# A change to a kernel

A Trainium2 kernel in raw Bass. Each change is traced through the code before it is run; then its result is given, and at the end why.

## The inputs

From the reference program:

~~~python
kernel_name = 'mk_gnn_preln_d4_gnn_r16_82a6d6'
~~~

The reference program's inputs, by name, type and shape:

~~~text
x: float32 [6250, 256]
src: int32 [106250]
dst: int32 [106250]
edge_attr_10: float32 [106250, 10]
edge_attr_4: float32 [106250, 4]
edge_weight: float32 [106250]
node_vec1: float32 [6250, 1]
L0_gnn_W_li0: float32 [64, 64]
L0_gnn_W_li1: float32 [64, 64]
L0_gnn_W_lm0: float32 [64, 64]
L0_gnn_W_lm1: float32 [64, 64]
L0_gnn_W_mlp1: float32 [10, 100]
L0_gnn_W_mlp2: float32 [100, 256]
L0_gnn_W_lo0: float32 [128, 64]
L0_gnn_W_lo1: float32 [128, 64]
L1_gnn_W: float32 [4, 256, 64]
L1_gnn_att: float32 [4, 128]
L2_gnn_w_nbr: float32 [256, 256]
L2_gnn_w_own: float32 [256, 256]
L2_gnn_bias: float32 [256]
L3_gnn_Wq: float32 [256, 256]
L3_gnn_bq: float32 [256]
L3_gnn_Wk: float32 [256, 256]
L3_gnn_bk: float32 [256]
L3_gnn_Wv: float32 [256, 256]
L3_gnn_bv: float32 [256]
L3_gnn_Wo: float32 [256, 256]
L3_gnn_bo: float32 [256]
L3_gnn_W1: float32 [256, 512]
L3_gnn_b1: float32 [512]
L3_gnn_W2: float32 [512, 256]
L3_gnn_b2: float32 [256]
L3_gnn_bn1_g: float32 [256]
L3_gnn_bn1_b: float32 [256]
L3_gnn_bn2_g: float32 [256]
L3_gnn_bn2_b: float32 [256]
~~~

## The kernel

This version passes the check below. Parts that the changes do not touch are left out, as marked.

~~~python
import math
import numpy as np
N = 6250
D = 256
E = 106250
P = 128
NT = 2 * math.ceil(N / P / 2)
NP = NT * P
FULL, REST = N // P, N % P
ET = math.ceil(E / P)
EPAD = ET * P
U, U2 = 8, 16
LAG = 3
K = U2 * math.ceil((ET + math.ceil(N / P) - 1) / U2)
KB = math.ceil(K / P)
KP = KB * P
NOWHERE = 16383
BIG = 1.0e38
EPS = 1e-5
# ... lines 20 to 25 stand in the diff
    from contextlib import ExitStack
    F32, I32, BF16 = mybir.dt.float32, mybir.dt.int32, mybir.dt.bfloat16
    ALU = mybir.AluOpType
    ACT = mybir.ActivationFunctionType
    AX = mybir.AxisListType
    ds = bass.ds
    def dram(name, shape, dt=F32):
        return nc.dram_tensor(name, shape, dt).ap()
    stages = []
    class Stage(ExitStack):
        def __init__(self):
            super().__init__()
            stages.append(self)
            self.tag = f"_{len(stages)}"
            self.sems = []
        def sb(self, name, shape, dt=F32):
            return self.enter_context(nc.sbuf_tensor(name + self.tag, list(shape), dt))
# ... lines 43 to 49 left out
        def sem(self, name):
            handle = nc.alloc_semaphore(name + self.tag)
            self.sems.append(handle)
            return handle
        def __exit__(self, *exc):
            if self.sems and exc[0] is None:
                nc.clear_and_free_semaphores(self.sems)
                nc.all_engine_barrier(sem_only=True)
            return super().__exit__(*exc)
    def chain(eng, sem, base=0):
        count = [0]
        def link(ins):
            count[0] += 1
            ins.then_inc(sem, 1)
            eng.wait_ge(sem, base + count[0])
        return link
    dst_pad, src_pad, w_pad = dram("dst_pad", [EPAD], I32), dram("src_pad", [EPAD], I32), dram("w_pad", [EPAD])
# ... lines 67 to 73 stand in the diff
    top = Stage()
    with top:
        ident = top.sb("ident", [P, P])
        iota = top.sb("iota", [P, P])
        ones = top.sb("ones", [P, P])
        relS = top.sb("relS", [P, KP])
        wS = top.sb("wS", [P, KP])
        srcI = top.sb("srcI", [P, KP], I32)
        nodeR = top.sb("nodeR", [1, KP + LAG], I32)
        nodeA = top.sb("nodeA", [1, KP], I32)
        score3 = top.sb("score3", [P, NT, H3])
        cnt = top.sb("cnt", [P, NT])
        dis = top.sb("dis", [P, NT])
        AHEAD = -1
        def pipelined(eng, count, unroll, peel, *parts):
# ... lines 89 to 115 left out
        def gather_indices(act, u, ahead, ib, s_ib, s_cons, s_gt):
            def fetch(k, j):
                nc.scalar.activation(ib[:, j:j + 4], srcI[:, ds(k, 4)], ACT.Copy).then_inc(s_ib, 1)
# ... lines 119 to 127 left out
        def gather_rows(pool, u, G, ib, gate, rows, s_ib, s_g, s_gt):
            pool.memset(gate[:, :], 1.0).then_inc(s_gt, 1)
            pool.wait_ge(s_gt, 1)
            def do(k, j):
# ... lines 132 to 135 left out
                pool.indirect_dma_start(G[j][:, :], None, rows,
# ... lines 137 to 140 left out
        def step_nodes(eng, u):
# ... lines 142 to 144 left out
            def load(k, j):
                if j == 0:
                    _, values = nc.values_load_multi_w_load_instructions(
                        nodeR[0:1, ds(k, u)], engines=[eng.engine], min_val=0, max_val=NT - 1,
                        skip_runtime_bounds_check_because="the setup clamps every step's node to the node tiles")
                    at.update((q, v) for q, v in enumerate(values))
            return load, node
        def adder(dve, acc, pM, R, s_m, s_acc, node):
            def do(k, j):
                dve.wait_ge(s_m, k + 1)
                freed(dve, s_acc, k)
                at = tile(acc, node(k, j))
                nc.vector.tensor_tensor(at, at, pM[j % R][:, :], ALU.add).then_inc(s_acc, 1)
            return do
        def edge_attention(H, tab, acc, W, node_sc, slope, zero_to, loops):
            C, C4, R, NB = 32, 8, 3, 2
            NC, TAIL = math.ceil(K / C), K - C * (math.ceil(K / C) - 1)
            GR, ROW = H // 4, D + H
# ... lines 163 to 169 stand in the diff
                thr = se.sb("thr", [P, 3, KP + 1])
                relj = se.sb("relj", [P, NC])
                brk = [se.sb(f"brk{j}", [P, V + 1]) for j in range(2)]
                far = [se.sb(f"far{j}", [P, 4, P]) for j in range(2)]
                xs, gK, e, f, m = (se.sb(n, [P, V]) for n in ("xs", "gK", "e", "f", "m"))
                self_s, dK = (se.sb("self_s", [P, V]), se.sb("dK", [P, V])) if loops else (None, None)
                u = gK if loops else e
                TA, TB, CF, CB, cF, cB = (se.sb(n, [P, GR, 32]) for n in ("TA", "TB", "CF", "CB", "cF", "cB"))
                rF = [se.sb(f"rF{j}", [P, GR, 33]) for j in range(2)]
                rL = se.sb("rL", [P, GR, 33])
                dr, r, Rk, Lh, fS = se.sb("dr", [P, GR]), se.sb("r", [P, GR]), se.sb("Rk", [P, H]), se.sb("Lh", [P, P]), se.sb("fS", [P, H])
                pT = [se.ps(f"pT{j}", [P, 4, P]) for j in range(2)]
                pD = se.ps("pD", [P, C, H])
                pX = se.ps("pX", [P, 2 * V if loops else V])
                pF = se.ps("pF", [P, P + H])
                pI = pF[:, H:H + P]
                pM = [se.ps(f"pM{j}", [P, W]) for j in range(R)]
                s_ib, s_one, s_tt, s_tc, s_d, s_xs, s_ds, s_t, s_kc, s_dr, s_er, s_df, s_ex, s_st = (
                    se.sem(n) for n in ("s_ib", "s_one", "s_tt", "s_tc", "s_d", "s_xs", "s_ds", "s_t", "s_kc", "s_dr", "s_er", "s_df", "s_ex", "s_st"))
                s_R, s_f, s_bt, s_al, s_msg, s_m, s_acc, s_rs, s_v, s_z, s_rows, s_i = (
                    se.sem(n) for n in ("s_R", "s_f", "s_bt", "s_al", "s_msg", "s_m", "s_acc", "s_rs", "s_v", "s_z", "s_rows", "s_i"))
# ... lines 191 to 194 left out
                def over_chunks(eng, do):
                    for a_ in range(NC + 1):
                        do(a_, a_ % 2, C if a_ < NC - 1 else TAIL if a_ < NC else 0, 0 if a_ == 0 else TAIL if a_ == NC else C)
                def uses(c, par):
                    return (c - par) // 2 + 1
                with nc.Block() as block:
                    @block.gpsimd
                    def _(pool):
                        pool.memset(gate[:, :], 1.0).then_inc(s_i, 1)
                        pool.wait_ge(s_i, 1)
                        def gather(a_, par, n_a, n_b):
                            for q in range(n_a // 4):
                                if q == 0:
                                    pool.wait_ge(s_ib, a_ + 1)
                                freed(pool, s_m, C * a_ - 2 * C + 4 * q + 4)
                                w = par * C4 + q
                                pool.tensor_tensor(gate[0:1, w:w + 1], gate[0:1, 3 * C4:3 * C4 + 1], gate[0:1, 3 * C4:3 * C4 + 1], ALU.mult).then_inc(s_i, 1)
                                for j in range(4 * q, 4 * q + 4):
# ... lines 213 to 219 stand in the diff
                    @block.sync
                    def _(sp):
                        sp.dma_start(thr[:, :, :], rows[0:3, :].rearrange("(a r) k -> a r k", a=1).broadcast_to([P, 3, KP + 1])).then_inc(s_rows, 16)
                        with nc.allow_non_contiguous_dma(reason="28 chunk entries"):
                            sp.dma_start(relj[:, :], rows[3:4, 0:KP:C].broadcast_to([P, NC])).then_inc(s_rows, 16)
                        def masks(a_, par, n_a, n_b):
                            if n_a == 0:
                                return
                            freed(sp, s_al, a_ - 1)
                            for h in range(4):
                                of = rec[ds(C * a_, C), :, :]
                                for g in range(GR):
                                    sp.dma_start(brk[par][h * C:(h + 1) * C, g * P:(g + 1) * P], of[:, 0, :]).then_inc(s_rec[par], 16)
                                sp.dma_start(far[par][h * C:(h + 1) * C, :, :], of[:, 1:5, :]).then_inc(s_rec[par], 16)
                        over_chunks(sp, masks)
                    @block.vector
                    def _(dve):
                        at = {}
                        def mark(a_, par, q):
                            freed(dve, s_m, C * a_ - 2 * C + 4 * q + 4)
                            nc.vector.tensor_tensor(one[:, par * C + 4 * q:par * C + 4 * q + 4, :],
                                                    pI.unsqueeze(1).broadcast_to([P, 4, P]),
                                                    relS[:, ds(C * a_ + 4 * q, 4)].unsqueeze(2).broadcast_to([P, 4, P]),
                                                    ALU.is_equal).then_inc(s_one, 1)
                        def nodes_of(b_, z):
                            _, values = nc.values_load_multi_w_load_instructions(
                                nodeA[0:1, ds(C * b_ + 16 * z, 16)], engines=[dve.engine], min_val=0, max_val=NT - 1,
                                skip_runtime_bounds_check_because="the setup clamps every step's node to the node tiles")
                            at.update((16 * z + i, v) for i, v in enumerate(values))
                        def scores(b_, par, n):
# ... lines 250 to 252 left out
                            for g in range(GR):
                                ins = nc.vector.tensor_tensor(xs[:, g * P:(g + 1) * P].rearrange("p (h k) -> p k h", h=4)[:, 0:n, :],
                                                              pD[:, 0:n, 4 * g:4 * g + 4],
                                                              G[:, par * C:par * C + n, D + 4 * g:D + 4 * g + 4], ALU.add)
                            ins.then_inc(s_xs, 1)
                        def maxima(b_, par):
# ... lines 259 to 261 left out
                            k0 = C * b_
# ... lines 263 to 279 left out
                            for g in range(GR):
                                nc.vector.tensor_tensor_scan(rF[par][:, g, 1:33], thr[:, 1, ds(k0, 32)], TA[:, g, :],
                                                             rF[par][:, g, 0:1], ALU.add, ALU.max)
                                ins = nc.vector.tensor_tensor_scan(rL[:, g, 0:32][:, ::-1], thr[:, 2, ds(k0 * -1 + (KP - 32), 32)], TB[:, g, ::-1],
# ... lines 284 to 286 left out
                            nc.vector.tensor_tensor(CF[:, :, :], rF[par][:, :, 0:32], thr[:, 0:1, ds(k0, 32)].broadcast_to([P, GR, 32]), ALU.add)
                            link(nc.vector.tensor_tensor(CB[:, :, :], rL[:, :, 1:33], thr[:, 0:1, ds(k0 + 1, 32)].broadcast_to([P, GR, 32]), ALU.add))
# ... lines 289 to 301 left out
                        def factors(b_, par):
# ... lines 303 to 305 left out
                            nc.vector.tensor_scalar(Lh[:, :], iota[:, :], relj[:, ds(b_, 1)], None, ALU.is_equal).then_inc(s_R, 1)
# ... lines 307 to 310 left out
                        def rescale(b_):
# ... lines 312 to 314 left out
                            freed(dve, s_acc, C * b_)
                            row = acc[:, ds(at[0], 1), :]
                            z = row[:, :, 0:D].rearrange("p a (h c) -> p (a h) c", h=H)
                            nc.vector.tensor_tensor(z, z, fS[:, :].unsqueeze(2).broadcast_to([P, H, D // H]), ALU.mult).then_inc(s_rs, 1)
                            d = row[:, :, D:W].rearrange("p a (w h) -> p (a w) h", h=H)
                            nc.vector.tensor_tensor(d, d, fS[:, :].unsqueeze(1).broadcast_to([P, W // H - D // H, H]), ALU.mult).then_inc(s_rs, 1)
                        def weigh(b_, par, x, g):
# ... lines 322 to 324 left out
                            z = G[:, par * C + 2 * x:par * C + 2 * x + 2, 4 * g * F:4 * (g + 1) * F].rearrange("p s (h c) -> p s h c", h=4)
# ... lines 326 to 329 left out
                        def add(b_, j):
                            k = C * b_ + j
                            dve.wait_ge(s_m, k + 1)
# ... lines 333 to 336 left out
                            nc.vector.tensor_tensor(to, to, pM[j % R][:, :], ALU.add).then_inc(s_acc, 1)
# ... lines 338 to 372 left out
                    def _(act):
                        def fetch(c, par):
                            nc.scalar.activation(ib[:, par * C:(par + 1) * C], srcI[:, ds(C * c, C)], ACT.Copy).then_inc(s_ib, 1)
# ... lines 376 to 382 left out
                        def chunk(a_, par, n_a, n_b):
# ... lines 384 to 403 left out
                            if n_b:
# ... lines 405 to 412 left out
                                for g in range(GR):
                                    for w in range(2 if loops else 1):
                                        ins = nc.scalar.activation(G[:, (1 - par) * C:(1 - par) * C + n_b, D + w * H + 4 * g:D + w * H + 4 * g + 4],
# ... lines 416 to 426 left out
                    def _(pe):
                        at = {}
                        def nodes_of(a_, z):
                            _, values = nc.values_load_multi_w_load_instructions(
                                nodeA[0:1, ds(C * a_ + 16 * z, 16)], engines=[pe.engine], min_val=0, max_val=NT - 1,
                                skip_runtime_bounds_check_because="the setup clamps every step's node to the node tiles")
                            at.update((16 * z + i, v) for i, v in enumerate(values))
                        def turn(a_, par, q, of=range(4)):
                            x = C4 * a_ + q
                            for j in of:
                                if j == 0:
                                    pe.wait_ge(s_one, x + 1)
                                    freed(pe, s_tc, x - 1)
                                ins = nc.tensor.transpose(pT[q % 2][:, j, :], one[:, par * C + 4 * q + j, :], ident[:, :])
                                if j == 3:
                                    ins.then_inc(s_tt, 1)
                        def pick(a_, par, q, of=range(4)):
                            for j in of:
                                if j == 0:
                                    pe.wait_ge(s_tc, C4 * a_ + q + 1)
                                ins = nc.tensor.matmul(pD[:, 4 * q + j, :], oneT[q % 2][:, j, :], tile(node_sc, at[4 * q + j]), start=True, stop=True)
                                if j == 3:
                                    ins.then_inc(s_d, 1)
                        def scatter(b_, par, j):
                            k = C * b_ + j
# ... lines 452 to 458 stand in the diff
                                pe.wait_ge(s_xs, b_ + 1)
                                freed(pe, s_al, b_)
                                for g in range(GR):
                                    ins = nc.tensor.transpose(pX[:, g * P:(g + 1) * P], xs[:, g * P:(g + 1) * P], ident[:, :])
                                if loops:
                                    pe.wait_ge(s_ds, b_ + 1)
                                    for g in range(GR):
                                        ins = nc.tensor.transpose(pX[:, V + g * P:V + (g + 1) * P], self_s[:, g * P:(g + 1) * P], ident[:, :])
                                ins.then_inc(s_t, 1)
                            if n_a:
                                nodes_of(a_, 0)
                                turn(a_, par, 0)
                                for q in range(min(3, mq)):
                                    if q < 2:
                                        turn(a_, par, q + 1)
# ... lines 474 to 496 left out
        def edge_sum(u, rows, acc, hT, w_own):
            with Stage() as se:
                G = [se.sb(f"G{j}", [P, D]) for j in range(u)]
                ib, gate = se.sb("ib", [P, u], I32), se.sb("gate", [1, 5])
                R = 4
                one = [se.sb(f"one{j}", [P, P]) for j in range(R)]
                pM = [se.ps(f"pM{j}", [P, D]) for j in range(R)]
# ... lines 504 to 511 left out
                s_ib, s_gt, s_one, s_m, s_acc = (se.sem(n) for n in ("s_ib", "s_gt", "s_one", "s_m", "s_acc"))
                s_g = [se.sem(f"s_g{j}") for j in range(u)]
                with nc.Block() as block:
                    @block.gpsimd
                    def _(pool):
                        gather_rows(pool, u, G, ib, gate, rows, s_ib, s_g, s_gt)
                    @block.scalar
                    def _(act):
                        steps(act, u, (0, gather_indices(act, u, u // 2, ib, s_ib, s_m, s_gt)))
                    @block.vector
                    def _(dve):
                        load, node = step_nodes(dve, u)
                        def mark(k, j):
                            freed(dve, s_m, k - R + 1)
                            nc.vector.tensor_scalar(one[j % R][:, :], iota[:, :], relS[:, ds(k, 1)], wS[:, ds(k, 1)],
                                                    ALU.is_equal, ALU.mult).then_inc(s_one, 1)
                        def add(k, j):
                            dve.wait_ge(s_m, k + 1)
                            freed(dve, s_acc, added(k) - 1)
                            at = tile(acc, node(k, j))
                            nc.vector.tensor_tensor(at, at, pM[j % R][:, :], ALU.add).then_inc(s_acc, 1)
# ... lines 533 to 542 left out
                    def _(pe):
                        pe.wait_ge(s_w, 16)
                        def scatter(k, j):
                            pe.wait_ge(s_one, k + 1)
                            gathered(pe, u, s_g, k, j)
                            freed(pe, s_acc, added(k - R))
                            nc.tensor.matmul(pM[j % R][:, :], one[j % R][:, :], G[j][:, :], start=True, stop=True).then_inc(s_m, 1)
# ... lines 550 to 610 left out
        def newton_rsqrt(link, r, v, t):
            link(nc.vector.tensor_tensor(t, r, r, ALU.mult))
            link(nc.vector.tensor_tensor(t, t, v, ALU.mult))
            link(nc.vector.tensor_scalar(t, t, -0.5, 1.5, ALU.mult, ALU.add))
            link(nc.vector.tensor_tensor(r, r, t, ALU.mult))
        def tile(t, n):
            return t[:, ds(n, 1), :].rearrange("p a c -> p (a c)")
        AH, GT = 8, 5
        def node_stage(layer, x_sb, rstd, shift, wide, load, biases, act_end, dve_end, store, ready=None, RW=D, keep=None,
                       landed=None, finish=None, saved=None):
            with Stage() as st:
                y = [st.sb(f"y{j}", [P, D]) for j in range(2)]
                yT = [st.sb(f"yT{j}", [P, D]) for j in range(2)]
                ready = ready or {}
                w_sb = [ready[q] if q in ready else st.sb(f"w_sb{q}", [P, 2, w]) for q, w in enumerate(wide)]
# ... lines 626 to 632 stand in the diff
                bn, expo = st.sb("bn", [P, NT, 6]), st.sb("expo", [P, GT])
                mean, dif, ve = st.sb("mean", [P, NT]), st.sb("dif", [P, NT]), st.sb("ve", [P, NT])
                s_bn, s_ln, s_sh, s_sv = (st.sem(n) for n in ("s_bn", "s_ln", "s_sh", "s_sv"))
                if finish is not None:
                    finish.begin(st)
                loads = []
                n_st = len(store)
                def turned_rows(n, j):
                    return yT[j][:, :] if keep is None else tile(keep, n)
                with nc.Block() as block:
                    @block.sync
                    def _(sp):
                        if finish is not None:
                            for n in range(finish.R - 2):
                                finish.load(sp, n)
                        for dst, src in load(w_sb, b_sb):
                            loads.append(sp.dma_start(dst, src).then_inc(s_w, 16))
                        def out_rows(n, j):
                            sp.wait_ge(s_ae, n + 1)
                            sp.wait_ge(s_de, n + 1)
                            for dst, src in store:
# ... lines 654 to 659 stand in the diff
                        if saved is not None:
                            sp.wait_ge(s_sv, 16)
# ... lines 662 to 667 stand in the diff
                            pool.wait_ge(s_bn, GT * g + GT)
                            link(pool.tensor_tensor(mean[:, at], bn[:, at, 1], bn[:, at, 4], ALU.add))
                            link(pool.tensor_tensor(dif[:, at], bn[:, at, 1], bn[:, at, 4], ALU.subtract))
                            link(pool.tensor_tensor(ve[:, at], bn[:, at, 2], bn[:, at, 5], ALU.add))
                            link(pool.tensor_tensor(dif[:, at], dif[:, at], dif[:, at], ALU.mult))
                            link(pool.tensor_scalar(ve[:, at], ve[:, at], 1 / D, EPS, ALU.mult, ALU.add))
                            link(pool.tensor_scalar(dif[:, at], dif[:, at], 0.25, None, ALU.mult))
                            link(pool.tensor_tensor(ve[:, at], ve[:, at], dif[:, at], ALU.add))
                            link(pool.tensor_tensor(rstd[:, at], ve[:, at], expo[:, :], ALU.pow))
                            link(pool.tensor_tensor(dif[:, at], rstd[:, at], rstd[:, at], ALU.mult))
                            link(pool.tensor_tensor(dif[:, at], dif[:, at], ve[:, at], ALU.mult))
                            link(pool.tensor_scalar(dif[:, at], dif[:, at], -0.5, 1.5, ALU.mult, ALU.add))
                            link(pool.tensor_tensor(rstd[:, at], rstd[:, at], dif[:, at], ALU.mult))
                            link(pool.tensor_scalar(mean[:, at], mean[:, at], -0.5, None, ALU.mult))
                            pool.tensor_tensor(shift[:, at], mean[:, at], rstd[:, at], ALU.mult).then_inc(s_sh, 1)
# ... lines 683 to 688 left out
                    def _(act):
                        if saved is not None:
                            act.dma_start(*saved).then_inc(s_sv, 16)
                        def norm(n, j):
# ... lines 693 to 695 left out
                            nc.scalar.activation(y[j][:, :], tile(x_sb, n), ACT.Relu, bias=shift[:, ds(n, 1)],
                                                 scale=rstd[:, ds(n, 1)]).then_inc(s_y, 1)
                        def end(n, j):
                            act.wait_ge(s_o, n + 1)
                            freed(act, s_st[j], 8 * n_st * (n - j))
                            act_end(act, n, j, pO[j], row[j], aux[j]).then_inc(s_ae, 1)
                        tiles(act, (0, norm), (2, end), whole=True)
                    @block.vector
                    def _(dve):
                        def statistics(n):
                            if finish is not None:
                                finish.ready(dve, n)
                            if landed is not None and n % (NT // 5) == 0:
                                dve.wait_ge(landed[n // (NT // 5)], 16)
# ... lines 710 to 715 left out
                        def end(n, j):
                            dve.wait_ge(s_o, n + 1)
                            freed(dve, s_st[j], 8 * n_st * (n - j))
                            dve_end(dve, n, j, pO[j], row[j], aux[j], s_ae, b_sb).then_inc(s_de, 1)
# ... lines 720 to 731 left out
                    def _(pe):
# ... lines 733 to 739 left out
                        def multiply(n, j):
# ... lines 741 to 743 left out
                            for q, w in enumerate(wide):
# ... lines 745 to 749 left out
        with Stage() as st0:
# ... lines 751 to 755 left out
            with Stage() as st:
                x_sb = st.sb("x_in", [P, NT, D])
                rstd, shift = st.sb("rstd0", [P, NT]), st.sb("shift0", [P, NT])
                with Stage() as sx:
# ... lines 760 to 788 left out
                    s_const, s_zero, s_pad, s_first, s_row, s_ts = (sx.sem(n) for n in ("s_const", "s_zero", "s_pad", "s_first", "s_row", "s_ts"))
# ... lines 790 to 798 left out
                    with nc.Block() as block:
                        @block.sync
                        def _(sp):
                            with nc.allow_non_contiguous_dma(reason="one dst of each edge tile"):
                                sp.dma_start(first[0:1, 0:FT], a["dst"][0:FT * P].rearrange("(a t p) -> a t p", a=1, p=P)[:, :, 0]).then_inc(s_first, 16)
                                sp.dma_start(first[0:1, FT:ET], a["dst"][FT * P:FT * P + 1].rearrange("(a t) -> a t", a=1)).then_inc(s_first, 16)
                            for dst, src, w in ((dst_pad, a["dst"], 1), (src_pad, a["src"], 1), (w_pad, a["edge_weight"], 1),
                                                (a4_pad, a["edge_attr_4"].rearrange("e c -> (e c)"), 4),
                                                (a10_pad, a["edge_attr_10"].rearrange("e c -> (e c)"), NBAS)):
                                sp.dma_start(dst[0:E * w].rearrange("(a b) -> a b", a=50 * w),
                                             src.rearrange("(a b) -> a b", a=50 * w)).then_inc(s_pad, 16)
                            sp.wait_ge(s_zero, 3)
                            sp.dma_start(dst_pad[E:EPAD].rearrange("(a b) -> a b", a=1), padi[0:1, 0, 0:EPAD - E]).then_inc(s_pad, 16)
                            sp.dma_start(src_pad[E:EPAD].rearrange("(a b) -> a b", a=1), padi[0:1, 1, 0:EPAD - E]).then_inc(s_pad, 16)
                            sp.dma_start(w_pad[E:EPAD].rearrange("(a b) -> a b", a=1), zf[0:1, 0:EPAD - E]).then_inc(s_pad, 16)
                            sp.dma_start(a4_pad[4 * E:4 * EPAD].rearrange("(a b) -> a b", a=4), zf[0:4, 0:EPAD - E]).then_inc(s_pad, 16)
                            sp.dma_start(a10_pad[NBAS * E:NBAS * EPAD].rearrange("(a b) -> a b", a=NBAS), zf[0:NBAS, 0:EPAD - E]).then_inc(s_pad, 16)
# ... lines 816 to 818 left out
                            for f, w1 in enumerate(("L0_gnn_W_li1", "L0_gnn_W_lm1")):
# ... lines 820 to 831 left out
                            for f, w0 in enumerate(("L0_gnn_W_li0", "L0_gnn_W_lm0")):
# ... lines 833 to 849 left out
                            for r, row in enumerate((join, rowA, rowB, hit)):
                                sp.dma_start(rows[r:r + 1, :], row[0:1, :]).then_inc(s_rec, 16)
# ... lines 852 to 858 left out
                        def _(pool):
# ... lines 860 to 870 left out
                            pool.wait_ge(s_pad, 160)
                            for to, of, s in ((gdst, dst_pad, s_gd), (gsrc, src_pad, s_gs), (gw, w_pad, s_gw)):
                                for b in range(KB):
                                    pool.indirect_dma_start(to[:, b, :], None, rows_of(of),
                                                            bass.IndirectOffsetOnAxis(ap=tki[:, b:b + 1], axis=0)).then_inc(s, 16)
                            for b in range(KB):
                                if b > 1:
                                    pool.wait_ge(s_tr, 3 * KB + 4 * (b - 1))
                                pool.indirect_dma_start(g4[b % 2][:, :], None, rows_of(a4_pad),
# ... lines 880 to 882 left out
                                pool.indirect_dma_start(g10[b % 2][:, :], None, rows_of(a10_pad),
                                                        bass.IndirectOffsetOnAxis(ap=tki[:, b:b + 1], axis=0)).then_inc(s_g10[b % 2], 16)
                        @block.vector
                        def _(dve):
# ... lines 887 to 920 left out
                            for q, src in enumerate((dstK[:, :, 0], dstK[:, :, P - 1], relK[:, :, 0])):
# ... lines 922 to 961 left out
                            for q, row in enumerate((rowA, rowB, hit)):
                                dve.wait_ge(s_cr, q + 1)
                                for b in range(0, KB, 3):
                                    ins = nc.vector.tensor_copy(row[0:1, b * P:min(b + 3, KB) * P], pX[b // 3][0:1, 0:(min(b + 3, KB) - b) * P])
# ... lines 966 to 978 left out
                            for row in (rowA, rowB, hit):
                                nc.vector.memset(row[0:1, KP:KP + 1], -BIG)
# ... lines 981 to 1094 left out
                def act_end(act, n, j, pO, row, aux):
                    return nc.scalar.activation(row[:, :], pO[0][:, 0:D], ACT.Copy, scale=sc_f[:, ds(n, 1)])
                def dve_end(dve, n, j, pO, row, aux, s_ae, b):
                    xt = tile(x_sb, n)
                    nc.vector.scalar_tensor_tensor(aux[:, 0:MUL], pO[1][:, 0:MUL], sc_m[:, ds(n, 1)], xt[:, 0:MUL],
                                                   ALU.mult, ALU.add)
                    return nc.vector.scalar_tensor_tensor(
                        aux[:, MUL:D].rearrange("p (k m) -> p m k", m=3), pO[1][:, MUL:D].rearrange("p (m k) -> p m k", m=3),
                        sc_m[:, ds(n, 1)], xt[:, MUL:D].rearrange("p (k m) -> p m k", m=3), ALU.mult, ALU.add)
                node_stage(0, x_sb, rstd, shift, [D, D],
                           lambda w, b: [(w[q][:, :, :], wbig[:, q * D:(q + 1) * D].rearrange("(c p) n -> p c n", p=P)) for q in range(2)],
                           [0, 0], act_end, dve_end,
                           [(lambda n: table[0][ds(n * P, P), :], lambda row, aux: row[:, :]),
                            (lambda n: base0[ds(n * P, P), :], lambda row, aux: aux[:, :])])
            with Stage() as st:
                acc = st.sb("acc0", [P, NT, 2 * D])
                with Stage() as se:
                    NQ, GS, NZ = K // 4, 8, 3
                    G = se.sb("G", [P, GS, D])
# ... lines 1114 to 1117 left out
                    one = [se.sb(f"one{j}", [P, 4, P]) for j in range(2)]
# ... lines 1119 to 1122 left out
                    pM = [se.ps(f"pM{j}", [P, 2 * D]) for j in range(2)]
                    pI = se.ps("pI", [P, P])
                    s_w, s_z, s_c, s_i, s_y, s_v, s_p = (se.sem(n) for n in ("s_w", "s_z", "s_c", "s_i", "s_y", "s_v", "s_p"))
                    s_h, s_hs, s_e, s_one, s_m, s_acc = (se.sem(n) for n in ("s_h", "s_hs", "s_e", "s_one", "s_m", "s_acc"))
# ... lines 1127 to 1139 left out
                    with nc.Block() as block:
                        @block.sync
                        def _(sp):
                            sp.dma_start(w1[:, :], a["L0_gnn_W_mlp1"]).then_inc(s_w, 16)
                            for q, c in enumerate((0, 1, 3, 2)):
# ... lines 1145 to 1154 left out
                        def _(pool):
                            for k in range(K):
                                freed(pool, s_y, k - GS + 1)
                                pool.indirect_dma_start(G[:, k % GS, :], None, table[0],
                                                        bass.IndirectOffsetOnAxis(ap=srcI[:, k:k + 1], axis=0)).then_inc(s_g[k % GS], 16)
                        @block.scalar
                        def _(act):
# ... lines 1162 to 1166 left out
                            def vectors(q, s):
                                if 0 <= q < NQ:
                                    k = 4 * q + s
                                    act.wait_ge(s_g[k % GS], 16 * (k // GS) + 16)
                                    freed(act, s_m, k - 4 * NZ + 1)
                                    if s == 0:
                                        freed(act, s_v, 2 * q - 2)
                                    g = G[:, k % GS, :].rearrange("p (b c) -> p b c", c=MUL)
# ... lines 1175 to 1189 left out
                        def _(dve):
# ... lines 1191 to 1201 left out
                            def mark(q):
                                if 0 <= q < NQ:
                                    freed(dve, s_m, 4 * q - 4)
                                    nc.vector.tensor_tensor(one[q % 2][:, :, :], pI[:, :].unsqueeze(1).broadcast_to([P, 4, P]),
# ... lines 1206 to 1223 left out
                            def add(q, s):
                                k = 4 * q + s
                                if 0 <= q < NQ:
                                    if k % 16 == 0:
                                        _, values = nc.values_load_multi_w_load_instructions(
                                            nodeA[0:1, ds(k, 16)], engines=[dve.engine], min_val=0, max_val=NT - 1,
                                            skip_runtime_bounds_check_because="the setup clamps every step's node to the node tiles")
                                        at.update(enumerate(values))
                                    if k % 2 == 0 and k // 2 in s_clear:
                                        dve.wait_ge(s_clear[k // 2], 16)
                                    dve.wait_ge(s_m, k + 1)
                                    freed(dve, s_acc, k)
                                    to = tile(acc, at[k % 16])
                                    nc.vector.tensor_tensor(to, to, pM[k % 2][:, :], ALU.add).then_inc(s_acc, 1)
# ... lines 1238 to 1249 left out
                        def _(pe):
# ... lines 1251 to 1263 left out
                            def scatter(q, s):
                                if 0 <= q < NQ:
# ... lines 1266 to 1270 left out
                                    nc.tensor.matmul(pM[k % 2][:, :], one[q % 2][:, s, :], z_of(q)[:, s, :, :], start=True, stop=True).then_inc(s_m, 1)
# ... lines 1272 to 1277 left out
                with Stage() as se:
# ... lines 1279 to 1288 left out
                    with nc.Block() as block:
                        @block.sync
                        def _(sp):
# ... lines 1292 to 1294 left out
                            def base_rows(n, j):
                                freed(sp, s_x, n - 1)
                                sp.dma_start(bs[j][:, :], base0[ds(n * P, P), :]).then_inc(s_b[j], 16)
                            tiles(sp, (0, base_rows))
                        @block.scalar
                        def _(act):
                            def scaled(n, j):
                                freed(act, s_t, n - 1)
                                nc.scalar.activation(ms[j][:, :, :].rearrange("p (c h) k -> p h c k", h=2),
                                                     tile(acc, n).rearrange("p (h c k) -> p h c k", h=2, k=MUL), ACT.Copy,
                                                     scale=sc_o[:, ds(n, 1)]).then_inc(s_ms, 1)
                            def out_rows(n, j):
                                act.wait_ge(s_x, n + 1)
                                act.dma_start(x1[ds(n * P, P), :], xo[j][:, :]).then_inc(s_st[j], 16)
# ... lines 1309 to 1345 left out
        with Stage() as s12:
            acc = s12.sb("acc1", [P, NT, D + H1])
            x_sb = acc[:, :, 0:D]
            with Stage() as st1:
                F1 = D // H1
                sc_d = st1.sb("sc_d", [P, NT, H1])
                with Stage() as st:
                    x_in = st.sb("x_in1", [P, NT, D])
                    s_x1 = [st.sem(f"s_x1_{q}") for q in range(5)]
                    wz = st.sb("wz", [P, 2, D])
                    wa = st.sb("wa", [P, 2, 2 * H1])
                    att = st.sb("att", [P, H1, 2 * F1])
                    wp = st.sb("wp", [P, 2, D])
                    s_w, s_c = st.sem("s_w"), st.sem("s_c")
                    with nc.Block() as block:
                        @block.sync
                        def _(sp):
                            for h in range(H1):
                                sp.dma_start(wz[:, :, h * F1:(h + 1) * F1], a["L1_gnn_W"][h].rearrange("(c p) f -> p c f", p=P)).then_inc(s_w, 16)
                            sp.dma_start(att[:, :, :].rearrange("p h f -> p (h f)"),
                                         a["L1_gnn_att"].rearrange("(a h) f -> a (h f)", a=1).broadcast_to([P, H1 * 2 * F1])).then_inc(s_w, 16)
                            for q in range(5):
                                some = slice(q * NT // 5, (q + 1) * NT // 5)
                                sp.dma_start(x_in[:, some, :], x1.rearrange("(t p) c -> p t c", p=P)[:, some, :]).then_inc(s_x1[q], 16)
                        @block.vector
                        def _(dve):
                            dve.wait_ge(s_w, 16 * (H1 + 1))
                            link = chain(dve, s_c)
                            for half in range(2):
                                for c in range(2):
                                    link(nc.vector.tensor_tensor(wp[:, c, :].rearrange("p (h f) -> p h f", h=H1),
                                                                 wz[:, c, :].rearrange("p (h f) -> p h f", h=H1),
                                                                 att[:, :, half * F1:(half + 1) * F1], ALU.mult))
                                    link(nc.vector.tensor_reduce(wa[:, c, half * H1:(half + 1) * H1],
                                                                 wp[:, c, :].rearrange("p (h f) -> p h f", h=H1), AX.X, ALU.add))
                    def act_end(act, n, j, pO, row, aux):
                        return nc.scalar.activation(row[:, 0:D], pO[0][:, :], ACT.Copy)
                    def dve_end(dve, n, j, pO, row, aux, s_ae, b):
                        nc.vector.tensor_copy(row[:, D:D + H1], pO[1][:, 0:H1])
                        return nc.vector.tensor_copy(tile(sc_d, n), pO[1][:, H1:2 * H1])
                    node_stage(1, x_in, rstd, shift, [D, 2 * H1], lambda w, b: [], [0, 0], act_end, dve_end,
                               [(lambda n: table[1][ds(n * P, P), :], lambda row, aux: row[:, :])], ready={0: wz, 1: wa}, RW=D + H1, landed=s_x1)
                edge_attention(H1, table[1], acc, D + H1, sc_d, 0.01, -1000.0, False)
            class Layer1End:
                R = 20
                def begin(self, st):
                    self.xr = [st.sb(f"xr{j}", [P, D]) for j in range(self.R)]
                    self.den = st.sb("den", [P, NT, H1])
                    self.s_xr = [st.sem(f"s_xr{j}") for j in range(self.R)]
                    self.s_over, self.s_plus, self.s_den = st.sem("s_over"), st.sem("s_plus"), st.sem("s_den")
                def load(self, sp, n):
                    freed(sp, self.s_plus, n - self.R + 1)
                    sp.dma_start(self.xr[n % self.R][:, :], x1[n * P:(n + 1) * P, :]).then_inc(self.s_xr[n % self.R], 16)
                def prepare(self, dve):
                    link = chain(dve, self.s_den)
                    link(nc.vector.tensor_scalar(self.den[:, :, :], acc[:, :, D:D + H1], 1e-30, None, ALU.max))
                    link(nc.vector.reciprocal(self.den[:, :, :], self.den[:, :, :]))
                def first(self, n):
                    heads = acc[:, n, 0:D].rearrange("p (h f) -> p h f", h=H1)
                    nc.vector.tensor_tensor(heads, heads, self.den[:, n, :].unsqueeze(2).broadcast_to([P, H1, F1]), ALU.mult).then_inc(self.s_over, 1)
                def second(self, pool, n):
                    pool.wait_ge(self.s_over, n + 1)
                    pool.wait_ge(self.s_xr[n % self.R], n // self.R * 16 + 16)
                    pool.tensor_tensor(acc[:, n, 0:D], acc[:, n, 0:D], self.xr[n % self.R][:, :], ALU.add).then_inc(self.s_plus, 1)
                def ready(self, dve, n):
                    dve.wait_ge(self.s_plus, n + 1)
            def act_end(act, n, j, pO, row, aux):
                return nc.scalar.activation(row[:, :], pO[0][:, :], ACT.Copy)
            def dve_end(dve, n, j, pO, row, aux, s_ae, b):
                return nc.vector.tensor_tensor(tile(x_sb, n), tile(x_sb, n), b[1][:, :], ALU.add)
            with Stage() as st2:
                hT = st2.sb("hT2", [P, NT, D])
                node_stage(2, x_sb, rstd, shift, [D],
                           lambda w, b: [(w[0][:, :, :], a["L2_gnn_w_nbr"].rearrange("(c p) n -> p c n", p=P)),
                                         (b[1][:, :], a["L2_gnn_bias"].rearrange("(a n) -> a n", a=1).broadcast_to([P, D]))],
                           [0, D], act_end, dve_end, [(lambda n: table[2][ds(n * P, P), :], lambda row, aux: row[:, :])], keep=hT, finish=Layer1End())
                edge_sum(U2, table[2], x_sb, hT, a["L2_gnn_w_own"])
            F3 = D // H3
            with Stage() as st:
                qk = [st.sb(f"qk{j}", [P, 2 * D]) for j in range(2)]
                s_l = st.sem("s_l")
                def act_end(act, n, j, pO, row, aux):
                    act.wait_ge(s_l, 3 * n + 3)
                    return nc.scalar.activation(tile(score3, n), row[:, D:D + H3], ACT.Copy)
                def dve_end(dve, n, j, pO, row, aux, s_ae, b):
                    nc.vector.tensor_tensor(qk[j][:, :], pO[0][:, :], b[0][:, :], ALU.add).then_inc(s_l, 1)
                    dve.wait_ge(s_l, 3 * n + 1)
                    nc.vector.scalar_tensor_tensor(aux[:, :], qk[j][:, 0:D], 1 / math.sqrt(F3), qk[j][:, D:2 * D], ALU.mult, ALU.mult).then_inc(s_l, 1)
                    dve.wait_ge(s_l, 3 * n + 2)
                    nc.vector.tensor_reduce(row[:, D:D + H3], aux[:, :].rearrange("p (h c) -> p h c", h=H3), AX.X, ALU.add).then_inc(s_l, 1)
                    return nc.vector.tensor_tensor(row[:, 0:D], pO[1][:, :], b[1][:, :], ALU.add)
                def qkv(w, b):
                    for q, (name, o) in enumerate((("q", 0), ("k", D), ("v", 0))):
                        yield w[q // 2][:, :, o:o + D], a[f"L3_gnn_W{name}"].rearrange("(c p) n -> p c n", p=P)
                        yield b[q // 2][:, o:o + D], a[f"L3_gnn_b{name}"].rearrange("(a n) -> a n", a=1).broadcast_to([P, D])
                node_stage(3, x_sb, rstd, shift, [2 * D, D], qkv, [2 * D, D], act_end, dve_end,
                           [(lambda n: table[3][ds(n * P, P), :], lambda row, aux: row[:, :])], RW=D + H3,
                           saved=(x3.rearrange("(t p) c -> p t c", p=P), x_sb))
        with Stage() as st3:
            acc = st3.sb("acc3", [P, NT, D + 2 * H3])
            edge_attention(H3, table[3], acc, D + 2 * H3, score3, 0.2, None, True)
            x_sb = st3.sb("x_sb", [P, NT, D])
            rsg, brow = st3.sb("rsg", [P, D]), st3.sb("brow", [P, D])
            part, last = st3.sb("part", [P, D]), st3.sb("last", [P, D])
            def summing(dve, s_r, s_ps):
                def do(n, j):
                    if type(n) is int and n >= FULL:
                        return
                    dve.wait_ge(s_r, n + 1)
                    dve.wait_ge(s_ps, n + 1)
                    nc.vector.tensor_tensor(part[:, :], part[:, :], tile(acc[:, :, 0:D], n), ALU.add).then_inc(s_ps, 1)
                return do
            with Stage() as st:
                own, den = st.sb("own", [P, NT, H3]), st.sb("den", [P, NT, H3])
                alone = st.sb("alone", [P, NT])
                wo = st.sb("wo", [P, 2, D])
# ... lines 1462 to 1471 left out
                with nc.Block() as block:
                    @block.sync
                    def _(sp):
# ... lines 1475 to 1479 left out
                        def own_rows(n, j):
                            freed(sp, s_t, n - 3)
                            sp.dma_start(v[j][:, :], table[3][ds(n * P, P), 0:D]).then_inc(s_v[j], 16)
                        tiles4(sp, (0, own_rows))
                    @block.vector
                    def _(dve):
# ... lines 1486 to 1488 left out
                        link(nc.vector.tensor_tensor(own[:, :, :], acc[:, :, D + H3:D + 2 * H3],
                                                     alone[:, :].unsqueeze(2).broadcast_to([P, NT, H3]), ALU.add))
                        link(nc.vector.tensor_tensor(den[:, :, :], own[:, :, :], acc[:, :, D:D + H3], ALU.add))
                        link(nc.vector.reciprocal(den[:, :, :], den[:, :, :]))
                        heads = lambda t: t.rearrange("p (h c) -> p h c", h=H3)
                        wide = lambda t, n: t[:, ds(n, 1), :].rearrange("p a h -> p h a").broadcast_to([P, H3, F3])
# ... lines 1495 to 1511 left out
                    def _(act):
                        act.wait_ge(s_x, 80)
                        def norm(n, j):
                            freed(act, s_r, n - 3)
                            nc.scalar.activation(y[j][:, :], tile(x_sb, n), ACT.Relu, bias=shift[:, ds(n, 1)],
                                                 scale=rstd[:, ds(n, 1)]).then_inc(s_y, 1)
# ... lines 1518 to 1622 left out
            with Stage() as st:
                CH = NT // 5
                s_m, s_x, s_out = st.sem("s_m"), [st.sem(f"s_x{q}") for q in range(5)], st.sem("s_out")
                some = lambda t, q: t[:, q * CH:(q + 1) * CH, 0:D]
                with nc.Block() as block:
                    @block.vector
                    def _(dve):
                        def scaled(q):
                            nc.vector.tensor_tensor(some(acc, q), some(acc, q), rsg[:, :].unsqueeze(1).broadcast_to([P, CH, D]), ALU.mult).then_inc(s_m, 1)
                        def added(q):
                            dve.wait_ge(s_m, q + 1)
# ... lines 1634 to 1643 left out
                    def _(pool):
                        for q in (0, 2):
                            pool.wait_ge(s_m, q + 1)
# ... lines 1647 to 1669 left out
~~~

## The check

Each version is built for the chip and then run in the instruction-level simulator with its race detector on. The run must end, and the outputs must be finite and agree with the reference within bounds. A version can fail by a data race, a semaphore race, a deadlock, NaN or inf, wrong values, a read of memory that it has not written, or a refusal by the build. The simulator fills memory that was never written with NaN and refuses most reads of bytes that still belong to an earlier tile.

## Change 1, to the kernel above

~~~diff
--- before.py
+++ after.py
@@ -20,6 +20,7 @@
 MUL = 64
 NBAS, NHID = 10, 100
 H1, H3 = 4, 8
+WIDE = D + 16
 def build(nc, a, out):
     import concourse.bass as bass
     from concourse import mybir
@@ -67,7 +68,7 @@
     a4_pad, a10_pad = dram("a4_pad", [EPAD * 4]), dram("a10_pad", [EPAD * NBAS])
     node_i, node_f = dram("step_node_i", [KP], I32), dram("step_node_f", [KP])
     wbig = dram("wbig", [D, 2 * D])
-    table = [dram(f"table{n}", [NP, w]) for n, w in enumerate((D, D + H1, D, D + H3))]
+    table = [dram(f"table{n}", [NP, w]) for n, w in enumerate((D, WIDE, D, WIDE))]
     rec, rows = dram("step_rec", [KP, 5, P]), dram("step_rows", [4, KP + 1])
     rec10 = dram("step_a10", [KP, NBAS, P])
     base0, x1, x3 = dram("base0", [NP, D]), dram("x1", [NP, D]), dram("x3", [NP, D])
@@ -163,7 +164,7 @@
             V = GR * P
             ND = 4 * (GR + 1)
             with Stage() as se:
-                G = se.sb("G", [P, 2 * C, W])
+                G = se.sb("G", [P, 2 * C, WIDE])
                 one = se.sb("one", [P, 2 * C, P])
                 oneT = [se.sb(f"oneT{j}", [P, 4, P]) for j in range(NB)]
                 ib, gate = se.sb("ib", [P, 2 * C], I32), se.sb("gate", [1, 6 * C4])
@@ -213,7 +214,7 @@
                                     if j % 4 == 2:
                                         v = 4 * C4 + w
                                         pool.tensor_tensor(gate[0:1, v:v + 1], gate[0:1, 3 * C4:3 * C4 + 1], gate[0:1, 3 * C4:3 * C4 + 1], ALU.mult).then_inc(s_i, 1)
-                                    pool.indirect_dma_start(G[:, par * C + j, 0:ROW], None, tab,
+                                    pool.indirect_dma_start(G[:, par * C + j, :], None, tab,
                                                             bass.IndirectOffsetOnAxis(ap=ib[:, par * C + j:par * C + j + 1], axis=0)
                                                             ).then_inc(s_g[par * C4 + q], 16)
                         over_chunks(pool, gather)
@@ -452,7 +453,7 @@
                             if j % 2 == 0:
                                 pe.wait_ge(s_msg, 2 * C4 * b_ + j // 2 + 1)
                             freed(pe, s_acc, k - R + 1)
-                            nc.tensor.matmul(pM[j % R][:, :], one[:, par * C + j, :], G[:, par * C + j, :], start=True, stop=True).then_inc(s_m, 1)
+                            nc.tensor.matmul(pM[j % R][:, :], one[:, par * C + j, :], G[:, par * C + j, 0:W], start=True, stop=True).then_inc(s_m, 1)
                         def chunk(a_, par, n_a, n_b):
                             b_, mq = a_ - 1, n_a // 4
                             if n_b:
@@ -626,7 +627,8 @@
                 b_sb = [st.sb(f"b_sb{q}", [P, w]) if w else None for q, w in enumerate(biases)]
                 pT = [st.ps(f"pT{j}", [P, D]) for j in range(2)]
                 pO = [[st.ps(f"pO{j}_{q}", [P, w]) for q, w in enumerate(wide)] for j in range(2)]
-                row = [st.sb(f"row{j}", [P, RW]) for j in range(2)]
+                row = [st.sb(f"row{j}", [P, D if RW == D else WIDE]) for j in range(2)]
+                s_pad = st.sem("s_pad")
                 aux = [st.sb(f"aux{j}", [P, D]) for j in range(2)]
                 s_w, s_y, s_t, s_yt, s_o, s_ae, s_de = (st.sem(n) for n in ("s_w", "s_y", "s_t", "s_yt", "s_o", "s_ae", "s_de"))
                 s_st = [st.sem(f"s_st{j}") for j in range(2)]
@@ -654,6 +656,8 @@
                                 sp.dma_start(dst(n), src(row[j], aux[j])).then_inc(s_st[j], 16)
                             if finish is not None and n + finish.R - 2 < NT:
                                 finish.load(sp, n + finish.R - 2)
+                        if RW > D:
+                            sp.wait_ge(s_pad, 2)
                         tiles(sp, (0, out_rows), whole=True)
                         for j in range(2):
                             sp.wait_ge(s_st[j], 16 * n_st * (NT // 2))
@@ -662,6 +666,9 @@
                     @block.gpsimd
                     def _(pool):
                         link = chain(pool, s_ln)
+                        if RW > D:
+                            for j in range(2):
+                                pool.memset(row[j][:, RW:WIDE], 0.0).then_inc(s_pad, 1)
                         link(pool.memset(expo[:, :], -0.5))
                         def scales(g):
                             at = slice(GT * g, GT * g + GT)
~~~

### Trace

1. The hunks in order.
 - `WIDE = D + 16` is 272.
 - `table`: the widths (256, 260, 256, 264) become (256, 272, 256, 272).
 - `G` in `edge_attention` goes from `[P, 64, W]` to `[P, 64, 272]`.
 - The gather destination `0:ROW` becomes the whole slot.
 - The scatter matmul's moving operand becomes `0:W`.
 - `row[j]` in `node_stage` is `[P, 256]` if `RW == D`, else `[P, 272]`; there is a new semaphore `s_pad`.
 - SP waits for `s_pad` 2 before `tiles(...)` when `RW > D`.
 - GpSimd sets `row[j][:, RW:WIDE]` to 0.0 for j = 0, 1, each with an increment of `s_pad`.

2. Constants. ET = ceil(106250/128) = 831, K = 16·ceil((831+49-1)/16) = 880, KP = 896, NT = 50, NP = 6400. C = 32, NC = 28, TAIL = 880 - 864 = 16. Layer 1: H = 4, W = 260, ROW = 260. Layer 3: H = 8, W = 256 + 16 = 272, ROW = 264. So `G` grows by 12 columns in layer 1 and keeps its width in layer 3.

3. Do the stores match the tables in shape? Layer 0 passes no `RW`, so the default D gives a 256-wide `row` against `table[0]` of 256. Layer 2 likewise. Layer 1 has `RW=D + H1` = 260, a 272-wide `row`, stored by `row[:, :]` into `table[1][ds(n * P, P), :]` of 272. Layer 3 has `RW=D + H3` = 264, with 272 against 272. All four agree. The other printed read, `table[3][ds(n * P, P), 0:D]`, has a bounded slice and still takes columns 0 to 255.

4. Who writes all 272 columns of `row` before the store? Layer 1: ACT writes `row[:, 0:D]`, DVE writes `row[:, D:D + H1]` (256..259), and the memset writes 260..271. Layer 3: DVE writes `row[:, 0:D]` and `row[:, D:D + H3]` (256..263), and the memset 264..271. No gap and no overlap. The memset region is never written again, so the zeros serve for n = 0 to 49.

5. Is the store ordered behind the memsets? `pool.memset(row[j][:, RW:WIDE], 0.0).then_inc(s_pad, 1)` runs twice, and `sp.wait_ge(s_pad, 2)` stands before `tiles(sp, (0, out_rows), whole=True)`. Exactly two increments exist, so 2 means both are complete. At n = 0, `out_rows` also waits for `s_ae` 1 and `s_de` 1. At n = 25 and n = 49 the earlier wait still covers the pad. ACT and DVE touch disjoint bytes, so they need no order against the memset. Both `row` buffers are SBUF and fp32, which GpSimd may write. Closed.

6. Can the new wait deadlock? SP issues the weight loads first (`for dst, src in load(w_sb, b_sb)`), then waits. The memsets have no wait in front of them: `chain(pool, s_ln)` issues nothing by itself. So `s_pad` reaches 2 unconditionally. The chain on `s_ln` counts only `link` calls, and the memsets are not linked, so its counts stand. The next Pool instruction writes `expo`, other bytes, so the two need no order.

7. Does `s_pad` collide with the setup's `s_pad`? `nc.alloc_semaphore(name + self.tag)` gives each stage its own name, and the Python name is local to `node_stage`. The stage clears its semaphores after the block. SP has waited for both increments by then. In layers 0 and 2 it stays at 0 and is cleared untouched. One extra semaphore is small beside the layer 2 stage's 20 `s_xr`.

8. Gather, `G[:, par * C + j, :]` from `tab`. Destination is 272 elements per partition and source row is 272. Every row of all 50 tiles is stored with pad, so no unwritten DRAM is fetched within the 6400 rows. The number of indirect DMAs and of rows is unchanged; only the row length grows to 1088 bytes. `s_g` increments are unchanged.

9. Layer 3 is the delicate case: columns 264..271 were outside the gather and now it writes zeros there, while ACT writes `D + w * H + 4 * g` with w = 1, that is 264..271. Can the gather land after ACT's write and wipe it? DVE's `scores` reads `G[:, par * C:par * C + n, D + 4 * g:...]`, gathered data, and raises `s_xs`. PE does `pe.wait_ge(s_xs, b_ + 1)`, transposes and raises `s_t`. ACT's exponentials in the `if n_b:` part write w = 0 and w = 1 in the same inner loop. The w = 0 columns 256..263 were already both gather destination and ACT destination, so whatever orders those orders w = 1 too, since one DMA per slot carries both. The exact ACT wait is left out. A w = 1 write is issued right after the w = 0 write of the same g on the same queue, so it cannot be earlier than the gather's completion if w = 0 is not; for g = 0 the w = 0 write comes first.

10. Can the next gather into the slot overwrite columns 264..271 too early? Chunk a uses par = a % 2. At a = 2, q = 0 the pool line is `freed(pool, s_m, C * a_ - 2 * C + 4 * q + 4)`, value 4: matmuls 0..3 done, and those are the last readers of slots 0..3. At a = 2, q = 7 it is 32. At a = 27, par 1, q = 3 (TAIL 16), it is 864 - 64 + 16 = 816, covering k = 800..815, which are chunk 25's first 16 slots. Matmul k reads `G[..., 0:W]` = 0:272, the self columns included, so its completion implies the ACT write of that slot was consumed. For a = 0, 1 the bound is at most 0, and no earlier user of this `G` exists except possible initialisation in lines left out; those cannot be judged. Closed on the printed lines.

11. Layer 1: columns 260..271 of `G` receive zeros and nobody printed reads them. The matmul takes `0:W` = 0:260 into `pM[j]` of `[P, 260]`, shapes equal. Layer 3 takes 0:272 into `[P, 272]`, 1088 bytes, inside one 2 KiB bank. PSUM allocation is untouched.

12. Space. Layer 1's `G` grows by 64·12·4 = 3072 bytes to 69632. Top tiles: 1536 + 10752 + 7180 + 1600 + 800 = 21868. Layer 1 attention: `acc` 52000, `sc_d` 800, `G` 69632, `one` 32768, `oneT` 4096, `ib`/`gate` 448, `thr` 10764, the other tiles about 9520; total with the top about 201900. Layer 3's attention had the same 69632 `G` before, with `acc` 54400 and larger V = 256 tiles: about 210330, and that fitted. Layer 1 stays below it, with the same outer stage around both. In `node_stage` the rows grow by 96 bytes (layer 1) and 64 bytes (layer 3), and those stages lack the 100 KiB of `G` and `one`. No overflow.

13. Weighing. No fault was met. Values are unchanged: the pad is zero, then unused in layer 1 and overwritten by the exponentials in layer 3. The riskiest new access is the gather's write of columns 264..271 in layer 3. It closes by `freed(pool, s_m, C * a_ - 2 * C + 4 * q + 4)` against the previous use, and by the `s_xs` to `s_t` chain against ACT's write. What remains is left-out code that might take the full width of `G` or touch those columns early. The forecast is a pass.

Verdict before the run: it passes the check (chance of passing: 90 in 100).

### Result

The version passed the check. It also gave the right result on a Trainium2 chip.

## Why change 1 passed

A near version read memory that it had not written, or went out of bounds:

~~~text
RuntimeError: Attempt to read data for sbuf tensor row0_12 (id: 113) accessed memory that's potentially conflicting with
  - acc0_6 (line 43, 
~~~

From that version to this one (the hunks that bear on the fault; 4 others are left out):

~~~diff
--- before.py
+++ after.py
@@ -628,5 +628,6 @@
                 pT = [st.ps(f"pT{j}", [P, D]) for j in range(2)]
                 pO = [[st.ps(f"pO{j}_{q}", [P, w]) for q, w in enumerate(wide)] for j in range(2)]
-                row = [st.sb(f"row{j}", [P, RW]) for j in range(2)]
+                row = [st.sb(f"row{j}", [P, D if RW == D else WIDE]) for j in range(2)]
+                s_pad = st.sem("s_pad")
                 aux = [st.sb(f"aux{j}", [P, D]) for j in range(2)]
                 s_w, s_y, s_t, s_yt, s_o, s_ae, s_de = (st.sem(n) for n in ("s_w", "s_y", "s_t", "s_yt", "s_o", "s_ae", "s_de"))
@@ -656,4 +657,6 @@
                             if finish is not None and n + finish.R - 2 < NT:
                                 finish.load(sp, n + finish.R - 2)
+                        if RW > D:
+                            sp.wait_ge(s_pad, 2)
                         tiles(sp, (0, out_rows), whole=True)
                         for j in range(2):
@@ -664,4 +667,7 @@
                     def _(pool):
                         link = chain(pool, s_ln)
+                        if RW > D:
+                            for j in range(2):
+                                pool.memset(row[j][:, RW:WIDE], 0.0).then_inc(s_pad, 1)
                         link(pool.memset(expo[:, :], -0.5))
                         def scales(g):
@@ -1386,5 +1392,5 @@
                         return nc.vector.tensor_copy(tile(sc_d, n), pO[1][:, H1:2 * H1])
                     node_stage(1, x_in, rstd, shift, [D, 2 * H1], lambda w, b: [], [0, 0], act_end, dve_end,
-                               [(lambda n: table[1][ds(n * P, P), :], lambda row, aux: row[:, :])], ready={0: wz, 1: wa}, RW=D + PADS, landed=s_x1)
+                               [(lambda n: table[1][ds(n * P, P), :], lambda row, aux: row[:, :])], ready={0: wz, 1: wa}, RW=D + H1, landed=s_x1)
                 edge_attention(H1, table[1], acc, D + H1, sc_d, 0.01, -1000.0, False)
             class Layer1End:
~~~

The change stores and gathers rows 272 columns wide, while `act_end` and `dve_end` of layer 1 write only columns 0 to 259 of `row`. The store `lambda row, aux: row[:, :]` therefore also reads columns 260 to 271. They are covered by `pool.memset(row[j][:, RW:WIDE], 0.0).then_inc(s_pad, 1)`, issued for both buffers. `sp.wait_ge(s_pad, 2)` before `tiles(sp, (0, out_rows), whole=True)` orders the first store behind both.

The near version widened layer 1's `row` through `RW=D + PADS` (the value of `PADS` is not printed; 16 would give the 272 of the table), but had neither memset nor wait. Its run stopped at a read of `row0_12` that potentially conflicts with `acc0_6`. Counting the printed stages makes `_12` the layer 1 `node_stage` and `_6` the stage that allocates `acc0`. The printed part of the message does not name the reader. The only read of layer 1's `row` in the printed code is the row store, since `act_end` and `dve_end` only write it; that store took pad bytes that still belonged to the freed `acc0`. Passing `RW=D + H1` makes the slice `RW:WIDE` exactly the unwritten columns.

The rule comes from the check: most reads of bytes that still belong to an earlier tile are refused, even if the value is unused. In layer 1 the scatter takes `0:W`, 260 columns, so the printed readers never use the pad. A harmful effect of the near version on a chip was not run.

The trace in hindsight. The forecast was right. Steps 4 and 5 decided it: they account for all 272 columns of `row` and order the store behind both memsets, exactly what the near version lacked. Recounting gives 21868 bytes for the top tiles, about 201890 for layer 1 attention, about 210330 for layer 3, and 816 for the last gather wait. Step 13 ranked the layer 3 gather as riskiest, whereas the near run failed at the row pad. Step 9 rests on an ACT wait that is left out, and step 10 on the body of `freed`, also left out. The pass settles both for the simulator; the chip run gave the right result.

To carry over. When a staging tile and its DRAM row are widened past what the compute writes, check that every padded column is written in each buffer, and that the store waits for it, even if no later consumer uses the pad.
